# Random-feature linear attention followed by a top-2 mixture of eight experts

A Trainium2 kernel in raw Bass, and a series of changes to it. Each change is traced through the code, then its result is given.

The attention part runs eight batches of 16 units: the PE writes angles into a ring of three `ang` slots, the vector engine rounds them to whole turns, the scalar engine takes sines into `feats`, and squares are divided between vector and pool engines by `POOL_SQ`. The two banks of `misc` carry in turn the transposes, projections, key-value sums, outputs, logits and ranks, and most of a batch's tail runs inside the next batch's steps. The pool engine scatters each routed row to `routed_dram` by indirect DMA, one send per pick and tile, and a second loop of 71 tiles runs the experts. Each engine has its own instruction stream, and counted semaphores (a fixed number of increments per batch) are what order them.

## The inputs

The reference program's inputs, by name, type and shape:

~~~text
L0_attn_x: float32 [8, 512, 128]
L0_attn_proj_mat: float32 [8, 128]
L0_attn_Wq: float32 [128, 128]
L0_attn_bq: float32 [128]
L0_attn_Wk: float32 [128, 128]
L0_attn_bk: float32 [128]
L0_attn_Wv: float32 [128, 128]
L0_attn_bv: float32 [128]
L0_attn_Wo: float32 [128, 128]
L0_attn_bo: float32 [128]
L0_ffn_W1: float32 [8, 128, 512]
L0_ffn_b1: float32 [8, 512]
L0_ffn_W2: float32 [8, 512, 128]
L0_ffn_b2: float32 [8, 128]
L0_ffn_Wr: float32 [128, 8]
L0_ffn_br: float32 [8]
~~~

## The kernel

This version passes the check below. Parts that the changes do not touch are left out, as marked.

~~~python
import math
from contextlib import ExitStack
import concourse.bass as bass
from concourse import mybir
F32 = mybir.dt.float32
U32 = mybir.dt.uint32
BF16 = mybir.dt.bfloat16
F32R = mybir.dt.float32r
F16 = mybir.dt.float16
ALU = mybir.AluOpType
ACT = mybir.ActivationFunctionType
AX = mybir.AxisListType
P = 128
BATCH, LEN = 8, 512
LT = LEN // P
TILES = BATCH * LT
HEADS, DH = 16, 8
HG = 4
G = HEADS // HG
PADH = P // G
FEAT = 128
PARTS = 2
SPL = PARTS * PARTS
BO_PARTS = 3
PADW = PADH + DH
STK = SPL * G * DH
EXP, HID, HT = 8, 512, 4
UC = 1024
UNITS = 2 * HG * G * LEN // UC
HALF = UNITS // 2
RING = 3
KV_STEP = [4, 5, 6, 7, 8, 9, 10, 11]
KV_LAST = [5, 5, 6, 7, 8, 9, 10, 11]
N_WLOADS = 12
N_SETUP = 4
BO_STEPS = 10
POOL_SQ = (1, 3, 4, 6, 8, 10, 12)
TURN = 1.0 / (2.0 * math.pi * math.sqrt(DH))
MAGIC = 12582912.0
TWO_PI = 6.2831850051879883
EPS = 1e-5
KV_SCALE = 1.0 / FEAT
MAGIC_LAST = 0.5 - 1.0 / 256
TOPK = 2
ROWS = BATCH * LEN
REGION = ROWS + P
XW = P + 3
N_TILES = 72
RUN = 71
UNROLL = 8
RING_X = UNROLL
QUAD = UNROLL // 2
AHEAD = 2
SEND_LAG = 3
AT_W1, AT_B2, AT_B1 = HID, 2 * HID, 2 * HID + P
WROW = AT_B1 + HT
W_RING = 4
NOW = WROW - AT_W1
EARLY_TILES = 40
EARLY_BATCHES = 6
BIAS_E = EXP // 2
ADDS_ON_DVE = (0, 1, 2, 3, 5, 15, 16, 24, 25, 26, 27, 28, 29, 30, 31, 32)
SENDS_AT = 24
READS_AT = 4
SUMS_ON_PE = (4, 6, 7)
LAST_CUT = 3
def slot(phase, u):
    return (UNITS * phase + u) % RING
def before(u, pool):
    return sum((x in POOL_SQ) == pool for x in range(u))
def build(nc, x, proj, Wq, bq, Wk, bk, Wv, bv, Wo, bo, W1, b1, W2, b2, Wr, br,
          c_ident, c_negi, c_mask, c_iota, c_base, c_tile, c_tri, c_tok, c_pad, out):
    parts_dram = nc.dram_tensor("parts_dram", [BATCH, 2, PARTS, P, LEN], F32).ap()
    routed_dram = nc.dram_tensor("routed_dram", [(EXP + 1) * REGION, XW], F32).ap()
    expert_dram = nc.dram_tensor("expert_dram", [TOPK * ROWS + N_TILES * P, P], F32).ap()
# ... lines 76 to 78 left out
    with ctx:
        def sb(name, shape, dt=F32):
            return ctx.enter_context(nc.sbuf_tensor(name, shape, dt))
        def sem(name):
            return ctx.enter_context(nc.semaphore(name))
        ident = sb("ident", [P, P])
        negi = sb("negi", [P, P], F16)
        mask = sb("mask", [P, G])
        w_raw = sb("w_raw", [P, 4, P])
        wo_perm = sb("wo_perm", [P, P])
        wT = sb("wT", [P, 3, P])
        woT = sb("woT", [P, P])
        bqk = sb("bqk", [2, P])
        bqk_p = sb("bqk_p", [2, P])
        bqk_t = sb("bqk_t", [P, 2])
# ... lines 94 to 155 left out
        def take(n):
            free_at[0] += n
            return fflat[:, free_at[0] - n:free_at[0]]
# ... lines 159 to 174 left out
        def cut(n):
            table_at[0] += n
            return tflat[:, table_at[0] - n:table_at[0]]
# ... lines 178 to 190 left out
        ang = ctx.enter_context(nc.psum_tensor("ang", [P, 3, UC], F32))
        misc = ctx.enter_context(nc.psum_tensor("misc", [P, 2, 512], F32))
# ... lines 193 to 218 left out
        def wait(eng, name, per, b, off):
            sm = s[name] if isinstance(name, str) else name
            if isinstance(b, int):
                if per * b + off > 0:
                    eng.wait_ge(sm, per * b + off)
            else:
                eng.wait_ge(sm, b * per + off)
        def hold(eng, name, per, b, off):
            wait(eng, name, per, b, off)
            if not isinstance(b, int):
                eng.sem_inc(s["held"], 1)
# ... lines 230 to 235 left out
        def back(i, r, n):
            return (i, r - n) if r >= n else (i - 1, r - n + UNROLL)
        def dense(pads):
            return pads.rearrange("p n (a w) -> p n a w", a=HG)[:, :, :, 0:DH]
        tile8 = [P, LT, EXP]
        def sum_parts(n):
            return (slice(0, LAST_CUT), slice(LAST_CUT, LT)) if n == BATCH - 1 else (slice(0, LT),)
        def sum_at(n, part):
            bank = banks[SUMS_ON_PE.index(n) + (part.start > 0)]
            return bank[:, part.start * P:part.stop * P]
# ... lines 246 to 250 left out
        def over(v, shape):
            return v.broadcast_to(shape)
        def tile_steps(steps):
            for n in range(RUN + SEND_LAG):
                steps(n, *divmod(n, UNROLL))
# ... lines 256 to 259 left out
        def entry(engine, n):
            return nc.values_load_multi_w_load_instructions(tab_e[0:1, n:n + 1], engines=[engine], min_val=0,
                                                            max_val=EXP - 1)[1][0]
        def expert(x_e):
            return experts[:, bass.ds(x_e, 1), :].rearrange("p a n -> p (a n)")
        def sequences(body):
            for b in range(BATCH):
                body(b, b % RING)
# ... lines 268 to 271 left out
        def x_of(b):
            return x_all[:, b * LT:(b + 1) * LT, :]
        @block.sync
        def _(sp):
# ... lines 276 to 286 left out
            def write(b, side):
# ... lines 288 to 290 left out
                hold(sp, "parts_out", 32, b, 16 * side + 16)
            def read(b, side, hg):
                hold(sp, "angles", UNITS, b, HALF * side + 2 * hg + 2 - UNITS)
                rows = parts_dram[b, side].rearrange("i (d h) n -> (i d) (h n)", d=DH)
                src = rows[:, hg * G * LEN:(hg + 1) * G * LEN].rearrange("r (g n) -> r g n", g=G)
                half = PARTS * DH * G
                for j in range(PARTS):
                    sp.dma_start(stk[j * half:(j + 1) * half, side, hg, :].bitcast(F32), src).then_inc(stk_in[side][hg], 16)
            def at_unit(b, u):
                hold(sp, "angles", UNITS, b, u + 1)
            def load_x(b):
                sp.dma_start(x_of(b), x_rows[b]).then_inc(x_rows_in[b], 16)
# ... lines 303 to 386 left out
        def _(pe):
# ... lines 388 to 390 left out
            pe.transpose(raw_bank[0][:, P:P + 2], bqk_p[:, :], ident[0:2, 0:2]).then_inc(s["raw_T"], 1)
            def x_T(b, *free):
                pe.wait_ge(x_rows_in[b], 16)
                if free:
                    wait(pe, *free)
                for t in range(LT):
                    mm = pe.transpose(misc[:, 0, t * P:(t + 1) * P], x_of(b)[:, t, :], ident[:, :])
                mm.then_inc(s["xT_mm"], 1)
            def project(side, bank, b, *free):
                wait(pe, "xT_ev", 1, b, 1)
                wait(pe, *free)
                pe.matmul(misc[:, bank, :], wT[:, side, :], xT[:, :], start=True, stop=True)\
                    .then_inc(s["kq"[side] + "_mm"], 1)
            def v_product(b, bank, *free):
                wait(pe, *free)
                for t in range(LT):
                    mm = pe.matmul(misc[:, bank, t * P:(t + 1) * P], xT[:, t * P:(t + 1) * P], wT[:, 2, :],
                                   start=True, stop=True)
                mm.then_inc(s["v_mm"], 1)
# ... lines 410 to 417 left out
            def wo_turn():
                pe.wait_ge(s["pad_ok"], 2)
                pe.wait_ge(s["xT_ev"], 2)
                pe.transpose(misc[:, 0, 0:P], wo_perm[:, :], ident[:, :])
                pe.wait_ge(s["b1_in"], 16)
                pe.transpose(misc[:, 0, P:P + EXP * HT], b1_raw[:, :], ident[0:EXP * HT, 0:EXP * HT])\
                    .then_inc(s["raw_T"], 1)
            def first_heads(i):
                if i == 0:
                    pe.wait_ge(s["sel_ok"], 1)
                    pe.wait_ge(s["raw_ev"], 2)
                    pe.wait_ge(s["k_ev"], 1)
                else:
                    pe.wait_ge(s["split"], 1)
                mm = pe.matmul(sel_out, sel[:, i, :], parts[:, 0, i, :], start=(i == 0), stop=(i == PARTS - 1))
                if i == PARTS - 1:
                    mm.then_inc(s["sel_mm"], 1)
            def angles(b, ph, u):
                side, hg, half = u // HALF, u % HALF // 2, u % 2
                if b == 0 and u < 2:
# ... lines 438 to 440 left out
                elif half == 0:
                    wait(pe, stk_in[side][hg], 16 * PARTS, b, 16 * PARTS)
                wait(pe, "sines", UNITS, b, u - RING + 1)
                a = ang[:, slot(ph, u), :]
# ... lines 445 to 454 left out
                mm.then_inc(s["angles"], 1)
            def reduce_turns(b, ph, u):
                wait(pe, "rounded", UNITS, b, u + 1)
                for t in range(2):
                    mm = pe.matmul(ang[:, slot(ph, u), t * 512:(t + 1) * 512], negi[:, :],
                                   turns[:, u % 2, t * 512:(t + 1) * 512], start=False, stop=True,
                                   skip_group_check=True)
                mm.then_inc(s["reduced"], 1)
            def squared(b, u):
                wait(pe, "sq_v", UNITS - len(POOL_SQ), b, before(u + 1, False))
                wait(pe, "sq_p", len(POOL_SQ), b, before(u + 1, True))
            def kv_product(b, u, *free):
                hg, half = u // 2, u % 2
                squared(b, u)
                if u == 0:
                    wait(pe, "v_ev", 1, b, 1)
                    wait(pe, *free)
                for t in range(2):
                    for g in range(G):
                        at = (t * G + g) * FEAT
                        mm = pe.matmul(misc[32 * g:32 * g + 32, 0, 0:2 * FEAT].rearrange("p (a m) -> p a m", a=2),
                                       v_pad[:, 2 * half + t, g, hg * PADH:(hg + 1) * PADH],
                                       feats[:, u, :, at:at + FEAT],
                                       start=(u == 0 and t == 0), stop=(u == HALF - 1 and t == 1),
                                       skip_group_check=True)
                mm.then_inc(s["kvT_mm"], 1)
            def v_total(b, *free):
                wait(pe, *free)
                pe.matmul(misc[:, 1, P:P + 2], wT[:, 2, :], x_sum[:, b % 2, :], start=True, stop=True,
                          skip_group_check=True).then_inc(s["v_sum_mm"], 1)
            def kv_turn(b):
                wait(pe, "kvT_ev", 1, b, 1)
                for a in range(2):
                    mm = pe.transpose(misc[:, 0, a * P:(a + 1) * P], kvT[:, a, :], ident[:, :])
                mm.then_inc(s["kv_mm"], 1)
            def out_product(b, hg, a, *free):
                u = HALF + 2 * hg
                if a == 0:
                    wait(pe, "sines", UNITS, b, u + 2)
                else:
                    squared(b, u + 1)
                if hg == 0 and a == 0:
                    wait(pe, "kv_ev", 1, b, 1)
                    wait(pe, *free)
                for g in range(G):
                    mm = pe.matmul(misc[32 * g:32 * g + 32, 1, :], kv_pad[:, a, g, hg * PADH:(hg + 1) * PADH],
                                   feats[:, 2 * hg + g // 2, a, (g % 2) * LEN:(g % 2 + 1) * LEN],
                                   start=(hg == 0 and a == 0), stop=(hg == HG - 1 and a == 1),
                                   skip_group_check=True)
                if a == 1:
                    mm.then_inc(s["out_mm"], 1)
            def wo_product(b):
                wait(pe, "out_ev", 1, b, 1)
                pe.wait_ge(s["bo_ok"], BO_STEPS)
                pe.matmul(misc[:, 1, :].rearrange("p (t d) -> p t d", t=LT), ones_3[:, :],
                          bo_3[:, :].unsqueeze(1).broadcast_to([2 * PADH + 1, LT, P]),
                          start=True, stop=False, skip_group_check=True)
                for t in range(LT):
                    mm = pe.matmul(misc[:, 1, t * P:(t + 1) * P], outT[:, t * P:(t + 1) * P], woT[:, :],
                                   start=False, stop=(t == LT - 1), skip_group_check=True)
                mm.then_inc(s["wo_mm"], 1)
            def rows_T(b, *free):
                wait(pe, "xn_ok", 1, b, 1)
                wait(pe, *free)
                for t in range(LT):
                    mm = pe.transpose(misc[:, 1, t * P:(t + 1) * P], rows_s[:, t, 0:P], ident[:, :])
                mm.then_inc(s["xr_mm"], 1)
            def logits(b, *free):
                wait(pe, "xr_ev", 1, b, 1)
                wait(pe, *free)
                for t in range(LT):
                    mm = pe.matmul(misc[:, 1, t * EXP:(t + 1) * EXP], xr_T[:, t * P:(t + 1) * P], wr_s[:, :],
                                   start=True, stop=True)
                mm.then_inc(s["lg_mm"], 1)
            def ranks(b, *free):
                wait(pe, "picked", 1, b, 1)
                wait(pe, *free)
                o = misc[:, 1, :]
                n = LT * EXP
                pe.matmul(o[:, 0:n], tri[:, :], picks[:, :], start=True, stop=False, skip_group_check=True)
                for t in range(1, LT):
                    pe.matmul(o[:, t * EXP:n], ones_b[:, :], picks[:, 0:n - t * EXP],
                              start=False, stop=False, skip_group_check=True)
                for t in range(LT):
                    mm = pe.matmul(o[:, n:n + EXP], ones_b[:, :], picks[:, t * EXP:(t + 1) * EXP],
                                   start=False, stop=(t == LT - 1), skip_group_check=True)
                mm.then_inc(s["rk_mm"], 1)
            def bias_partial(h, *free):
                pe.wait_ge(s["w2_in"], 16 * EXP)
                pe.wait_ge(s["b1_ok"], 1)
                wait(pe, *free)
                for x_e in range(h * BIAS_E, (h + 1) * BIAS_E):
                    at = (x_e % BIAS_E) * P
                    for j in range(HT):
                        b1_col = b1_s[:, x_e * HT + j:x_e * HT + j + 1]
                        mm = pe.matmul(misc[32 * j:32 * j + 32, 0, at:at + P], b1_col.broadcast_to([P, 32]),
                                       experts[:, x_e, j * P:(j + 1) * P],
                                       start=True, stop=True, skip_group_check=True)
                mm.then_inc(s["bp_mm"], 1)
            def bias_final(h, *free):
                pe.wait_ge(s["bp_ev"], h + 1)
                wait(pe, *free)
                pe.matmul(misc[:, 1, :], part_32[:, :].broadcast_to([P, P]), bias_part[h], start=True, stop=True)\
                    .then_inc(s["b2_mm"], 1)
            def body(b, ph):
                first = isinstance(b, int) and b == 0
                last = isinstance(b, int) and b == BATCH - 1
                for u in range(UNITS):
                    angles(b, ph, u)
                    if not (first and u == 0):
                        reduce_turns(b, ph, u - 1)
                    if u == 0 and not first:
                        out_product(b - 1, 2, 0)
                    if last and u == 0:
                        bias_partial(0, "v_ev", 1, b, 1)
                    if u == 1 and not last:
                        x_T(b + 1, *(("q_ev", 1, b, 1) if first else ("v_ev", 1, b, 1)))
                    if first and u == 3:
                        wo_turn()
                    if u == 1 and not first:
                        out_product(b - 1, 2, 1)
                    if u == 2 and not first:
                        out_product(b - 1, 3, 0)
                    if u == 3 and not first:
                        out_product(b - 1, 3, 1)
                    if last and u in (6, 7):
                        bias_final(u - 6, *(("y_ok", 1, b, 0) if u == 6 else ("b2_ok", 1, 0, 1)))
                    if last and u == 2:
                        bias_partial(1, "bp_ev", 1, 0, 1)
                    for step in (k for k, at in enumerate(KV_LAST if last else KV_STEP) if at == u):
                        kv_product(b, step, *(("raw_ev", 1, b, 3) if first else ("bp_ev", 1, 0, 2) if last
                                                             else ("xT_ev", 1, b, 2)))
                    if u == 4 and not first:
                        wo_product(b - 1)
                    if u == 6 and not last:
                        project(0, 1, b + 1, *(("v_ev", 1, b, 1) if first else ("y_ok", 1, b, 0)))
                    if u == 7 and not last:
                        project(1, 1, b + 1, "k_ev", 1, b, 2)
                    if u == 8 and not first:
                        rows_T(b - 1, *(("b2_ok", 1, 0, 2) if last else ("q_ev", 1, b, 2)))
                    if u == 9:
                        v_total(b, *(("q_ev", 1, b, 2) if first else ("xr_ev", 1, b, 0)))
                        if not first:
                            logits(b - 1, "xr_ev", 1, b, 0)
                    if u == 12:
                        kv_turn(b)
                        if not first:
                            ranks(b - 1, "lg_ok", 1, b, 0)
                    if u == 13:
                        out_product(b, 0, 0, *(("q_ev", 1, b, 2) if first else ("based", 1, b, 0)))
                        out_product(b, 0, 1)
                    if u == 14:
                        out_product(b, 1, 0)
                    if u == 15:
                        out_product(b, 1, 1)
                        if not last:
                            v_product(b + 1, 0, "kv_ev", 1, b, 1)
            first_heads(0)
            v_product(0, 1, "k_ev", 0, 0, 1)
            first_heads(1)
            pe.wait_ge(s["setup"], N_SETUP)
            sequences(body)
            e = BATCH
# ... lines 618 to 633 left out
            def second_layer(i, r, x_e):
                wait(pe, "h_e", UNROLL, i, r + 1)
                wait(pe, "y_e", UNROLL, i, r - 1)
                for j in range(HT):
                    mm = pe.matmul(y_bank[r % 2][:, 0:P], hidT[:, r % 2, j * P:(j + 1) * P],
                                   expert(x_e)[:, j * P:(j + 1) * P],
                                   start=(j == 0), stop=(j == HT - 1))
                mm.then_inc(s["y_t"], 1)
            def steps(n, i, r):
# ... lines 643 to 645 left out
                    wo_product(e - 1)
                if n == 9:
                    rows_T(e - 1, "y_ok", 1, e, 0)
                if n == 11:
                    logits(e - 1, "xr_ev", 1, e, 0)
                if n == 18:
                    ranks(e - 1, "lg_ok", 1, e, 0)
                if 1 <= n <= RUN:
                    second_layer(*back(i, r, 1), of_tile[n - 1])
                if n + 2 < RUN:
                    x_turn(i, r + 2)
                if n + 1 < RUN:
                    if n + 1 == EARLY_TILES:
# ... lines 659 to 681 left out
        def _(act):
            def out_evac(b):
# ... lines 684 to 686 left out
                act.activation(outT[:, :], misc[:, 1, :], ACT.Identity, bias=c_sum[:, :]).then_inc(s["out_ev"], 1)
            def proj_evac(b, side, bank):
                wait(act, "kq"[side] + "_mm", 1, b, 1)
                wait(act, "split", 2, b, side - 1)
# ... lines 691 to 693 left out
                act.activation(qk_f[:, side, :], misc[:, bank, :], ACT.Identity,
                               bias=bqk_t[:, side:side + 1], scale=TURN).then_inc(s["kq"[side] + "_ev"], 1)
            def sines(b, ph, u):
                wait(act, "reduced", UNITS, b, u + 1)
                if u < HALF:
# ... lines 699 to 705 left out
            def rows_evac(b):
                wait(act, "xr_mm", 1, b, 1)
                act.activation(xr_T[:, :], misc[:, 1, :], ACT.Copy).then_inc(s["xr_ev"], 1)
            of_tile = []
            def bias_evac(h):
                act.wait_ge(s["bp_mm"], h + 1)
                act.wait_ge(s["v_mm"], BATCH)
                act.activation(bias_part[h], misc[:, 0, :], ACT.Copy).then_inc(s["bp_ev"], 1)
            def normalize(b):
                act.wait_ge(s["ln_shift"], 1)
# ... lines 716 to 730 left out
            act.activation(warm[:, :], zero_t[:, :], ACT.Sin)
            act.wait_ge(s["raw_ev"], 1)
            proj_evac(0, 0, 1)
            proj_evac(0, 1, 0)
            act.wait_ge(s["sel_mm"], 1)
            for half in range(2):
                at = slice(half * LEN // 2, (half + 1) * LEN // 2)
                act.activation(stk[:, 0, 0, at], sel_out[:, at], ACT.Copy).then_inc(s["sel_ev"], 1)
            def body(b, ph):
                first = isinstance(b, int) and b == 0
                last = isinstance(b, int) and b == BATCH - 1
                for u in range(UNITS):
                    if last and u in (1, 3):
                        bias_evac(u // 2)
                    if last and u == 14:
                        act.wait_ge(s["tab_ok"], 2)
                        of_tile.append(entry(mybir.EngineType.Activation, 0))
                    if u == 3 and not first:
                        out_evac(b - 1)
                    if u in (6, 7) and not last:
                        proj_evac(b + 1, u - 6, 1)
                    if u == 8 and not first:
                        rows_evac(b - 1)
                    sines(b, ph, u)
# ... lines 755 to 801 left out
        def _(dve):
            dve.memset(zero_t[:, :], 0.0).then_inc(s["consts"], 1)
            dve.memset(x_sum[:, :, :], 0.0).then_inc(s["consts"], 1)
            dve.memset(eps_t[:, :], EPS)
            dve.memset(ones_b[:, :], 1.0)
            dve.memset(half_t[:, :], -0.5)
            dve.memset(part_32[:, :], 1.0 / 32)
            def x_evac(b):
# ... lines 810 to 812 left out
                dve.tensor_scalar(xT[:, :], misc[:, 0, :], 1.0, 0.0, ALU.mult, ALU.add,
                                  accum_out=x_sum[:, b % 2, 0:1]).then_inc(s["xT_ev"], 1)
            def permuted(w, bank, col):
                dve.tensor_copy(wT[:, w, :].rearrange("p (d h) -> p d h", d=DH),
                                bank[:, col:col + P].rearrange("p (h d) -> p d h", d=DH))
# ... lines 818 to 829 left out
            permuted(0, raw_bank[0], 0)
            dve.tensor_scalar(bqk_t[:, :], raw_bank[0][:, P:P + 2], TURN, None, ALU.mult).then_inc(s["raw_ev"], 1)
            x_evac(0)
            dve.wait_ge(s["raw_T"], 2)
            permuted(1, raw_bank[1], 0)
            dve.tensor_copy(wT[:, 2, :].rearrange("p (g a d) -> p g a d", a=HG, g=G),
                            raw_bank[1][:, P:2 * P].rearrange("p (a g d) -> p g a d", a=HG, g=G))\
                .then_inc(s["raw_ev"], 1)
            n_set = [0]
            def chain(ins):
                n_set[0] += 1
                ins.then_inc(s["setup"], 1)
                dve.wait_ge(s["setup"], n_set[0])
# ... lines 843 to 853 left out
            def late_setup():
# ... lines 855 to 860 left out
                for t in range(LT):
                    dve.tensor_scalar(bv_bc[:, t, :].rearrange("p (g a d) -> p g a d", a=HG, g=G),
                                      bv_raw[:, :].rearrange("p (a g d) -> p g a d", a=HG, g=G), KV_SCALE, None,
                                      ALU.mult).then_inc(s["consts"], 1)
            def round_turns(b, ph, u):
                wait(dve, "angles", UNITS, b, u + 1)
                wait(dve, "reduced", UNITS, b, u - 1)
                dve.tensor_scalar(turns[:, u % 2, :], ang[:, slot(ph, u), :], MAGIC, -MAGIC, ALU.add, ALU.add)\
                    .then_inc(s["rounded"], 1)
            def square(b, u):
                if u % UNITS in POOL_SQ:
                    return
                wait(dve, "sines", UNITS, b, u + 1)
                f = feats[:, u % HALF, 1, :]
                dve.tensor_tensor(f, f, f, ALU.mult).then_inc(s["sq_v"], 1)
            def v_total_evac(b):
                wait(dve, "v_sum_mm", 1, b, 1)
                dve.wait_ge(s["bv_ok"], 1)
                dve.tensor_scalar(v_sum[:, :], misc[:, 1, P:P + 1], -2.0 * KV_SCALE, bv_col[:, :],
                                  ALU.mult, ALU.add).then_inc(s["v_sum_ok"], 1)
            def kvT_evac(b):
                wait(dve, "kvT_mm", HALF, b, HALF)
                wait(dve, "v_sum_ok", 1, b, 1)
                dve.tensor_scalar(kvT[:, 1, :], misc[:, 0, FEAT:2 * FEAT], 4.0, v_sum[:, :], ALU.mult, ALU.add)
                dve.tensor_copy(kvT[:, 0, :], misc[:, 0, 0:FEAT]).then_inc(s["kvT_ev"], 1)
            def kv_evac(b):
                wait(dve, "kv_mm", 1, b, 1)
                wait(dve, "out_mm", HG, b, 0)
                dve.tensor_copy(dense(kv_pad[:, :, :, :].rearrange("p a g w -> p (a g) w")),
                                misc[:, 0, 0:2 * P].rearrange("p (g a d) -> p g a d", a=HG, d=DH))\
                    .then_inc(s["kv_ev"], 1)
            def c_evac(b):
                wait(dve, "kvT_ev", 1, b, 1)
                dve.tensor_reduce(c_raw[:, :], kvT[:, 1, :], AX.X, ALU.add).then_inc(s["c_raw_ok"], 1)
                wait(dve, "c_raw_ok", 1, b, 1)
                wait(dve, "out_ev", 1, b, 0)
                dve.tensor_scalar(c_sum[:, :], c_raw[:, :], -0.5, None, ALU.mult).then_inc(s["c_ev"], 1)
            def v_evac(b, bank):
                wait(dve, "v_mm", 1, b, 1)
                dve.scalar_tensor_tensor(out=dense(v_pad[:, :, :, :].rearrange("p t g w -> p (t g) w")),
                                         in0=misc[:, bank, :].rearrange("p (g a d) -> p g a d", a=HG, d=DH),
                                         scalar=KV_SCALE,
                                         in1=bv_bc[:, :, :].rearrange("p t (g a d) -> p (t g) a d", a=HG, d=DH),
                                         op0=ALU.mult, op1=ALU.add).then_inc(s["v_ev"], 1)
            def statistics(b):
                wait(dve, "y_ok", 1, b, 1)
                for t in range(LT):
                    ins = dve.bn_stats(stats[:, t, :], y[:, t, :])
                ins.then_inc(s["ln_stat"], 1)
            def moments(b):
                hold(dve, "ln_stat", 1, b, 1)
                for t in range(LT):
                    ins = dve.bn_aggr(mv[:, t, :], stats[:, t, :])
                ins.then_inc(s["ln_aggr"], 1)
            def take_logits(b):
                wait(dve, "lg_mm", 1, b, 1)
                dve.tensor_tensor(lg[:, :, :], misc[:, 1, 0:LT * EXP].rearrange("p (t e) -> p t e", e=EXP),
                                  over(br_bc[:, :].unsqueeze(1), tile8), ALU.add).then_inc(s["lg_ok"], 1)
            def largest(b):
                hold(dve, "lg_ok", 1, b, 1)
                for t in range(LT):
                    ins = dve.max(top8[:, t, :], lg[:, t, :])
                ins.then_inc(s["top_ok"], 1)
            def which(b):
                hold(dve, "top_ok", 1, b, 1)
                for t in range(LT):
                    ins = dve.max_index(idx8[:, t, :], top8[:, t, :], lg[:, t, :])
                ins.then_inc(s["idx_ok"], 1)
            n_picks = LT * EXP
            def take_ranks(b):
                wait(dve, "rk_mm", 1, b, 1)
                wait(dve, "based", 1, b, 0)
                dve.tensor_tensor(slot_m[:, :, :], misc[:, 1, 0:n_picks].rearrange("p (t e) -> p t e", e=EXP),
                                  over(base[:, :].unsqueeze(1), tile8), ALU.add).then_inc(s["slot_ok"], 1)
            def move_base(b):
                wait(dve, "slot_ok", 1, b, 1)
                dve.tensor_tensor(base[:, :], misc[:, 1, n_picks:n_picks + EXP], base[:, :], ALU.add)\
                    .then_inc(s["based"], 1)
            def slot_numbers(b):
                wait(dve, "slotk_ok", 1, b, 1)
                with nc.allow_low_precision(reason="one whole number among zeros, kept exactly"):
                    dve.tensor_reduce(slots[:, :, :], slot_k[:, :, :, :], AX.X, ALU.add).then_inc(s["slots_ok"], 1)
            def residual(b):
                wait(dve, "wo_mm", 1, b, 1)
                dve.wait_ge(x_rows_in[b], 16)
# ... lines 946 to 948 left out
            def wo_evac():
                dve.wait_ge(s["raw_T"], 3)
                b1_T = misc[:, 0, P:P + EXP * HT]
                dve.tensor_copy(b1_s[:, :], b1_T)
                dve.tensor_scalar(experts[:, :, AT_B1:WROW], b1_T.rearrange("p (e j) -> p e j", e=EXP), -1.0, None,
                                  ALU.mult).then_inc(s["b1_ok"], 1)
                dve.tensor_copy(woT[:, :], misc[:, 0, 0:P]).then_inc(s["raw_ev"], 1)
            def bias_add(h):
                dve.wait_ge(s["b2_mm"], h + 1)
# ... lines 958 to 971 left out
            def add_shifted(dst, prev, d):
                dve.tensor_copy(dst[:, 0:d], prev[:, 0:d])
                rchain(dve.tensor_tensor(dst[:, d:EXP], prev[:, d:EXP], prev[:, 0:EXP - d], ALU.add))
# ... lines 975 to 978 left out
            def late_counts():
                dve.wait_ge(s["tab_ok"], 2)
                dve.wait_ge(s["based"], BATCH)
                dve.tensor_copy(ends_u[:, :], base[:, :]).then_inc(s["pads_at"], 1)
                counted(MAGIC_LAST)
            def late_gains():
# ... lines 985 to 987 left out
            def late_sums():
                add_shifted(cum_a, full, 1)
                add_shifted(cum_b, cum_a, 2)
            def late_sum_4():
                add_shifted(cum_a, cum_b, 4)
            late = (slice(None), slice(0, late_n))
            late_cube = [P, late_n, EXP]
            def late_ends():
                ended_by(late_n, cum_a)
            def late_experts():
                rchain(dve.tensor_reduce(e_f[late], ended[late], AX.X, ALU.add))
            def late_steps():
                rchain(dve.tensor_tensor(ended[late], ended[late], over(gain.unsqueeze(1), late_cube), ALU.mult))
            def late_starts():
                rchain(dve.tensor_reduce(start_f[late], ended[late], AX.X, ALU.add))
# ... lines 1003 to 1010 left out
                rchain(dve.scalar_tensor_tensor(out=r_l, in0=e_l, scalar=float(REGION), in1=s_l,
                                                op0=ALU.mult, op1=ALU.add))
                rchain(dve.tensor_scalar(e_w[:, EARLY_TILES:N_TILES], e_l, float(EXP - 1), None, ALU.min))
                dve.tensor_copy(tab_row[:, EARLY_TILES:N_TILES], r_l).then_inc(s["tab_ok"], 1)
                dve.tensor_copy(tab_e[:, EARLY_TILES:N_TILES], e_w[:, EARLY_TILES:N_TILES]).then_inc(s["tab_ok"], 1)
            LAST_ROUND = ((7, bias_add), (8, bias_add))
            BEFORE_ROUND = ((6, moments), (10, take_logits))
            AFTER_ROUND = ((5, residual), (10, largest), (12, take_ranks), (12, move_base))
            AFTER_SQUARE = ((5, statistics), (10, which), (13, slot_numbers))
            def body(b, ph):
                first = isinstance(b, int) and b == 0
                last = isinstance(b, int) and b == BATCH - 1
                for u in range(UNITS):
                    for step, piece in (() if first else BEFORE_ROUND):
                        if u == step:
                            piece(b - 1)
                    for step, piece in (LAST_ROUND if last else ()):
                        if u == step:
                            piece(u - LAST_ROUND[0][0])
                    if u == 10:
                        v_total_evac(b)
                    round_turns(b, ph, u)
                    if u == 11:
                        kvT_evac(b)
                    if u == 12:
                        kv_evac(b)
                    for step, piece in (() if first else AFTER_ROUND):
                        if u == step:
                            piece(b - 1)
                    if u == 14:
                        c_evac(b)
                    if not (first and u < 2):
                        square(b, u - 2)
                    for step, piece in (() if first else AFTER_SQUARE):
                        if u == step:
                            piece(b - 1)
                    if u == 1 and not last:
                        x_evac(b + 1)
                    if first and u == 1:
                        late_setup()
                        dve.wait_ge(s["v_zero"], 2)
                        dve.wait_ge(s["consts"], 2 + LT)
                        v_evac(0, 1)
                    if first and u == 3:
                        wo_evac()
                    if u == 15 and not last:
                        v_evac(b + 1, 0)
            sequences(body)
            e = BATCH
            square(e, -2)
            square(e, -1)
            LAST_PIECES = ((1, residual), (2, statistics), (3, moments), (12, take_logits), (13, largest), (14, which),
                           (19, take_ranks), (20, move_base), (22, slot_numbers))
            LATE_TABLE = ((21, late_counts), (23, late_gains), (24, late_sums), (25, late_sum_4), (25, late_ends),
# ... lines 1065 to 1107 left out
            def add_input(i, r):
                wait(dve, x_in_sem[r % RING_X], 16, i, 16)
                wait(dve, "w_ok", UNROLL, i, r + 1)
                wait(dve, "y_e", UNROLL, i, r + 1 - W_RING)
                dve.tensor_tensor(xb[:, r % W_RING, :], xg[:, r % RING_X, 0:P], w_now[:, r % W_RING, HID:HID + P],
                                  ALU.add).then_inc(s["xb_v"], 1)
# ... lines 1114 to 1138 left out
            for n in range(BATCH):
                if n in SUMS_ON_PE:
                    dve.wait_ge(s["sum_mm"], SUMS_ON_PE.index(n) + 1)
                else:
                    dve.wait_ge(y_in_sem[n], 32)
                    dve.tensor_tensor(y_back[:, n, 0, :, :], y_back[:, n, 0, :, :], y_back[:, n, 1, :, :], ALU.add)\
                        .then_inc(s["sum2"], 1)
                    dve.wait_ge(s["sum2"], sum(m not in SUMS_ON_PE for m in range(n + 1)))
                for t in range(LT):
                    ins = dve.bn_stats(stats_f[:, n, t, :], summed_rows(n, t))
# ... lines 1149 to 1161 left out
        def _(pool):
            pool.memset(v_pad[:, :, :, :], 0.0).then_inc(s["v_zero"], 1)
            pool.memset(kv_pad[:, :, :, :], 0.0).then_inc(s["v_zero"], 1)
            def square(b, u):
                if u % UNITS not in POOL_SQ:
                    return
                wait(pool, "sines", UNITS, b, u + 1)
                f = feats[:, u % HALF, 1, :]
                pool.tensor_tensor(f, f, f, ALU.mult).then_inc(s["sq_p"], 1)
            def rsqrt(per, n, base):
                wait(pool, "ln_aggr", per, n, base + 1)
                pool.tensor_tensor(rstd[:, :], mv[:, :, 1], eps_t[:, :], ALU.add).then_inc(s["ln_eps"], 1)
                wait(pool, "ln_eps", per, n, base + 1)
                pool.tensor_tensor(shift[:, :], zero_t[:, :], mv[:, :, 0], ALU.subtract)
                pool.tensor_tensor(rstd[:, :], rstd[:, :], half_t[:, :], ALU.pow).then_inc(s["ln_pow"], 1)
                wait(pool, "ln_pow", per, n, base + 1)
                pool.tensor_tensor(shift[:, :], shift[:, :], rstd[:, :], ALU.mult).then_inc(s["ln_shift"], 1)
            def deviation(b):
# ... lines 1180 to 1214 left out
            def early_counts():
                pool.wait_ge(s["split"], 2 * BATCH)
                pool.wait_ge(s["based"], EARLY_BATCHES)
                chain(pool.tensor_tensor(cnt, base[:, :], base_0[:, :], ALU.subtract))
                chain(pool.tensor_scalar(cnt, cnt, 1.0 / P, -MAGIC_LAST, ALU.mult, ALU.add))
# ... lines 1220 to 1255 left out
            EARLY_TABLE = ((3, early_counts), (5, early_sums), (7, early_ends), (8, early_starts), (12, early_table))
            def body(b, ph):
                first = isinstance(b, int) and b == 0
                last = isinstance(b, int) and b == BATCH - 1
                for u in range(UNITS):
                    if not (first and u < 2):
                        square(b, u - 2)
                    if u == 6 and not first:
                        deviation(b - 1)
                        normalize(b - 1)
                    for step, piece in (EARLY_TABLE if last else ()):
                        if u == step:
                            piece()
                    if u in (7, 9) and not last:
                        split(pool, b + 1, (u - 7) // 2)
                    if first and u == 4:
                        bo_parts()
                    if u == 11 and not first:
                        chosen(b - 1)
                    if u == 13 and not first:
                        slots_of_picks(b - 1)
                    if u in (14, 15) and not first:
                        send_rows(b - 1, u - 14)
            def chosen(b):
                hold(pool, "idx_ok", 1, b, 1)
                pool.tensor_copy(pick_no[:, :, :], idx8[:, :, 0:TOPK]).then_inc(s["no_ok"], 1)
                wait(pool, "no_ok", 1, b, 1)
                for k in range(TOPK):
                    ins = pool.tensor_tensor(hot[:, k, :, :], over(iota[:, :].unsqueeze(1), tile8),
                                             over(pick_no[:, :, k:k + 1], tile8), ALU.subtract)
                ins.then_inc(s["off_ok"], 1)
                hold(pool, "off_ok", 1, b, 1)
                pool.tensor_scalar(hot[:, :, :, :], hot[:, :, :, :], 0.0, None, ALU.is_equal).then_inc(s["hot_ok"], 1)
                wait(pool, "hot_ok", 1, b, 1)
                pool.tensor_tensor(picks[:, :], hot[:, 0, :, :].rearrange("p t e -> p (t e)"),
                                   hot[:, 1, :, :].rearrange("p t e -> p (t e)"), ALU.add).then_inc(s["picked"], 1)
                pool.tensor_tensor(rows_s[:, :, P + 2:XW], top8[:, :, 0:1], top8[:, :, 1:2], ALU.subtract)
                pool.tensor_copy(rows_s[:, :, P:P + 1], pick_no[:, :, 0:1])
                pool.tensor_scalar(rows_s[:, :, P + 1:P + 2], rows_s[:, :, P + 1:P + 2], float(LEN), None, ALU.add)\
                    .then_inc(s["meta"], 1)
            def slots_of_picks(b):
                wait(pool, "slot_ok", 1, b, 1)
                for k in range(TOPK):
                    ins = pool.tensor_tensor(slot_k[:, k, :, :], hot[:, k, :, :], slot_m[:, :, :], ALU.mult)
                ins.then_inc(s["slotk_ok"], 1)
            def send_rows(b, k, tiles=range(LT)):
                hold(pool, "slots_ok", 1, b, 1)
                hold(pool, "meta", 1, b, 1)
                for t in tiles:
                    pool.indirect_dma_start(routed_dram, bass.IndirectOffsetOnAxis(slots[:, k, t:t + 1], 0),
                                            rows_s[:, t, :], None).then_inc(s["scattered"], 16)
            sequences(body)
            square(BATCH, -2)
            square(BATCH, -1)
            def add_input(i, r):
                wait(pool, x_in_sem[r % RING_X], 16, i, 16)
                wait(pool, "w_ok", UNROLL, i, r + 1)
                wait(pool, "y_e", UNROLL, i, r + 1 - W_RING)
                pool.tensor_tensor(xb[:, r % W_RING, :], xg[:, r % RING_X, 0:P], w_now[:, r % W_RING, HID:HID + P],
                                   ALU.add).then_inc(s["xb_p"], 1)
            def steps(n, i, r):
# ... lines 1317 to 1344 left out
_INS = ["attn_x", "attn_proj_mat", "attn_Wq", "attn_bq", "attn_Wk", "attn_bk", "attn_Wv", "attn_bv", "attn_Wo",
# ... lines 1346 to 1360 left out
def kernel(**inputs):
# ... lines 1362 to 1369 left out
    for name, a in every:
        arrays[name] = a
        args.append(nc.dram_tensor(name, a.shape, _mybir.dt.from_np(a.dtype), kind="ExternalInput").ap())
    args.append(nc.dram_tensor("out", (BATCH, LEN, P), F32, kind="ExternalOutput").ap())
# ... lines 1374 to 1377 left out
~~~

## The check

Each version is built for the chip and then run in the instruction-level simulator with its race detector on. The run must end, and the outputs must be finite and agree with the reference within bounds. A version can fail by a data race (a PSUM bank conflict among them), a semaphore race, a deadlock, NaN or inf, wrong values, a read of memory that it has not written, or a refusal by the build. The simulator fills memory that was never written with NaN and refuses most reads of bytes that still belong to an earlier tile.

## Change 1, to the kernel above

~~~diff
--- before.py
+++ after.py
@@ -34,7 +34,7 @@
 N_WLOADS = 12
 N_SETUP = 4
 BO_STEPS = 10
-POOL_SQ = (1, 3, 4, 6, 8, 10, 12)
+POOL_SQ = (1, 3, 4, 6, 8, 10, 12, 14)
 TURN = 1.0 / (2.0 * math.pi * math.sqrt(DH))
 MAGIC = 12582912.0
 TWO_PI = 6.2831850051879883
@@ -1039,8 +1039,10 @@
                             piece(b - 1)
                     if u == 14:
                         c_evac(b)
-                    if not (first and u < 2):
+                    if not (first and u < 2) and u != 11:
                         square(b, u - 2)
+                    if u == 12:
+                        square(b, 9)
                     for step, piece in (() if first else AFTER_SQUARE):
                         if u == step:
                             piece(b - 1)
@@ -1307,6 +1309,7 @@
             sequences(body)
             square(BATCH, -2)
             square(BATCH, -1)
+            send_rows(BATCH - 2, 1)
             def add_input(i, r):
                 wait(pool, x_in_sem[r % RING_X], 16, i, 16)
                 wait(pool, "w_ok", UNROLL, i, r + 1)
~~~

The change gives unit 14's square to the pool engine, moves the vector engine's square of unit 9 from step 11 to step 12, and adds a `send_rows(BATCH - 2, 1)` call after the pool's loop. Two things are to be checked: whether each count awaited on `scattered` still stands for the intended rows having landed, and whether the `sq_v` and `sq_p` increments come in the order `squared` assumes.

`send_rows` ends each of its four DMAs in `.then_inc(s["scattered"], 16)` and itself waits only on `slots_ok` and `meta`. In the last batch `send_rows(b - 1, u - 14)` already sends batch 6 with `k` = 0 at step 14 and `k` = 1 at step 15, so the loop makes 7 × 8 = 56 sends, 896 counts. The added call sends batch 6 with `k` = 1 again, through the same `slots[:, k, t:t + 1]`, to the same rows of `routed_dram`. Its 64 counts stand for no new row.

The squares keep their order. At step 12 unit 10 returns, unit 9 runs, and unit 11 follows at step 13; the pool takes 14 after 12.

Between the two sets of sends the pool runs only `square(BATCH, -2)` and `square(BATCH, -1)`, which never wait on `scattered`. The Trainium skill (DMA: Bandwidth & Descriptors) says that one queue does not order two DMAs' writes; only an awaited completion semaphore does. Both sets store equal bytes, but these are unordered writes to one row, a data race, and the surplus counts remain.

Verdict: it fails with a data race.

Result: the version failed with a data race.

~~~text
RaceCondition: Single-core race (core 0)
WRITE(routed_dram) without proper synchronization with prior op WRITE(routed_dram) that updates scattered to 848, but this WRITE only waited on scattered >= 768. Both are SDMA packets (numbered per (queue, engine) ring, over the whole run, in the order their producers registered them): prior is packet #52 on SWDGE queue 0 (qPoolDynamic) engine 0; current is packet #56 on SWDGE queue 0 (qPoolDynamic) engine 0: same ring (engine 0), but no packet from #52 up to (not including) #56 carries DMB or WB, and a bit on the later packet itself orders nothing before it. Remedy: DMB or WB on the earlier p [cut]
[cut]
~~~

## Change 2, to the kernel above

~~~diff
--- before.py
+++ after.py
@@ -34,7 +34,7 @@
 N_WLOADS = 12
 N_SETUP = 4
 BO_STEPS = 10
-POOL_SQ = (1, 3, 4, 6, 8, 10, 12)
+POOL_SQ = (1, 3, 4, 6, 8, 10, 12, 14)
 TURN = 1.0 / (2.0 * math.pi * math.sqrt(DH))
 MAGIC = 12582912.0
 TWO_PI = 6.2831850051879883
@@ -1014,9 +1014,9 @@
                 dve.tensor_copy(tab_row[:, EARLY_TILES:N_TILES], r_l).then_inc(s["tab_ok"], 1)
                 dve.tensor_copy(tab_e[:, EARLY_TILES:N_TILES], e_w[:, EARLY_TILES:N_TILES]).then_inc(s["tab_ok"], 1)
             LAST_ROUND = ((7, bias_add), (8, bias_add))
-            BEFORE_ROUND = ((6, moments), (10, take_logits))
-            AFTER_ROUND = ((5, residual), (10, largest), (12, take_ranks), (12, move_base))
-            AFTER_SQUARE = ((5, statistics), (10, which), (13, slot_numbers))
+            BEFORE_ROUND = ((6, moments), (10, take_logits), (13, move_base))
+            AFTER_ROUND = ((5, residual), (10, largest))
+            AFTER_SQUARE = ((5, statistics), (10, which), (12, take_ranks), (13, slot_numbers))
             def body(b, ph):
                 first = isinstance(b, int) and b == 0
                 last = isinstance(b, int) and b == BATCH - 1
@@ -1032,8 +1032,6 @@
                     round_turns(b, ph, u)
                     if u == 11:
                         kvT_evac(b)
-                    if u == 12:
-                        kv_evac(b)
                     for step, piece in (() if first else AFTER_ROUND):
                         if u == step:
                             piece(b - 1)
@@ -1053,6 +1051,8 @@
                         v_evac(0, 1)
                     if first and u == 3:
                         wo_evac()
+                    if u == 12:
+                        kv_evac(b)
                     if u == 15 and not last:
                         v_evac(b + 1, 0)
             sequences(body)
~~~

The change gives unit 14's square to the pool engine and, on the vector engine, moves `take_ranks` and `kv_evac` later in step 12 and `move_base` to the start of step 13. Two things are to be checked: whether `out_product` leaves the ranks in `misc[:, 1, :]` intact until `move_base` has read them, and whether the waits on `kv_ev` and `based` can always be met.

At PE step 12 `ranks(b - 1, "lg_ok", 1, b, 0)` fills 40 columns of `misc[:, 1, :]`. `take_ranks` reads the first 32 after `rk_mm` reaches b; `move_base` waits for `slot_ok` at b, reads the last 8 and raises `based` to b. The PE's next write to that bank is `out_product(b, 0, 0, ...)` at step 13, behind `("based", 1, b, 0)`, a wait for b. Both reads are over by then. Batch 0 has no ranks and waits on `q_ev`.

`kv_evac(b)` raises `kv_ev` once per batch, to b + 1. On the vector engine it now stands behind `take_ranks`, whose `rk_mm` comes from PE step 12; `kv_mm` comes from `kv_turn`, earlier in that step. The `out_mm` of 4b that it awaits comes from PE step 3. `move_base` needs only the vector engine's own `slot_ok`. Before `out_product` the PE needs `rounded` for unit 12, issued ahead of `take_ranks`. None of these increments waits for that `out_product`, so no circle closes.

`squared` derives its counts from `POOL_SQ`: eight squares per engine, with 14 issued after 12 on the pool.

Verdict: it passes the check.

Result: the version passed the check.

## Change 3, on top of change 2

~~~diff
--- before.py
+++ after.py
@@ -34,7 +34,7 @@
 N_WLOADS = 12
 N_SETUP = 4
 BO_STEPS = 10
-POOL_SQ = (1, 3, 4, 6, 8, 10, 12, 14)
+POOL_SQ = (1, 3, 4, 6, 8, 10, 12)
 TURN = 1.0 / (2.0 * math.pi * math.sqrt(DH))
 MAGIC = 12582912.0
 TWO_PI = 6.2831850051879883
@@ -52,6 +52,7 @@
 QUAD = UNROLL // 2
 AHEAD = 2
 SEND_LAG = 3
+AT_RANKS = 2 * FEAT + EXP
 AT_W1, AT_B2, AT_B1 = HID, 2 * HID, 2 * HID + P
 WROW = AT_B1 + HT
 W_RING = 4
@@ -487,7 +488,7 @@
                 for a in range(2):
                     mm = pe.transpose(misc[:, 0, a * P:(a + 1) * P], kvT[:, a, :], ident[:, :])
                 mm.then_inc(s["kv_mm"], 1)
-            def out_product(b, hg, a, *free):
+            def out_product(b, hg, a):
                 u = HALF + 2 * hg
                 if a == 0:
                     wait(pe, "sines", UNITS, b, u + 2)
@@ -495,7 +496,6 @@
                     squared(b, u + 1)
                 if hg == 0 and a == 0:
                     wait(pe, "kv_ev", 1, b, 1)
-                    wait(pe, *free)
                 for g in range(G):
                     mm = pe.matmul(misc[32 * g:32 * g + 32, 1, :], kv_pad[:, a, g, hg * PADH:(hg + 1) * PADH],
                                    feats[:, 2 * hg + g // 2, a, (g % 2) * LEN:(g % 2 + 1) * LEN],
@@ -526,10 +526,10 @@
                     mm = pe.matmul(misc[:, 1, t * EXP:(t + 1) * EXP], xr_T[:, t * P:(t + 1) * P], wr_s[:, :],
                                    start=True, stop=True)
                 mm.then_inc(s["lg_mm"], 1)
-            def ranks(b, *free):
+            def ranks(b, bank, *free):
                 wait(pe, "picked", 1, b, 1)
                 wait(pe, *free)
-                o = misc[:, 1, :]
+                o = misc[:, bank, AT_RANKS:]
                 n = LT * EXP
                 pe.matmul(o[:, 0:n], tri[:, :], picks[:, :], start=True, stop=False, skip_group_check=True)
                 for t in range(1, LT):
@@ -599,16 +599,16 @@
                     if u == 12:
                         kv_turn(b)
                         if not first:
-                            ranks(b - 1, "lg_ok", 1, b, 0)
+                            ranks(b - 1, 0, "kvT_ev", 1, b, 1)
                     if u == 13:
-                        out_product(b, 0, 0, *(("q_ev", 1, b, 2) if first else ("based", 1, b, 0)))
+                        out_product(b, 0, 0)
                         out_product(b, 0, 1)
                     if u == 14:
                         out_product(b, 1, 0)
                     if u == 15:
                         out_product(b, 1, 1)
                         if not last:
-                            v_product(b + 1, 0, "kv_ev", 1, b, 1)
+                            v_product(b + 1, 0, *(("kv_ev", 1, b, 1) if first else ("based", 1, b, 0)))
             first_heads(0)
             v_product(0, 1, "k_ev", 0, 0, 1)
             first_heads(1)
@@ -649,7 +649,7 @@
                 if n == 11:
                     logits(e - 1, "xr_ev", 1, e, 0)
                 if n == 18:
-                    ranks(e - 1, "lg_ok", 1, e, 0)
+                    ranks(e - 1, 1, "lg_ok", 1, e, 0)
                 if 1 <= n <= RUN:
                     second_layer(*back(i, r, 1), of_tile[n - 1])
                 if n + 2 < RUN:
@@ -927,6 +927,8 @@
                     ins = dve.max_index(idx8[:, t, :], top8[:, t, :], lg[:, t, :])
                 ins.then_inc(s["idx_ok"], 1)
             n_picks = LT * EXP
+            def ranks_of(b):
+                return misc[:, int(b == BATCH - 1), AT_RANKS:]
             def take_ranks(b):
                 wait(dve, "rk_mm", 1, b, 1)
                 wait(dve, "based", 1, b, 0)
@@ -1030,6 +1032,8 @@
                     if u == 10:
                         v_total_evac(b)
                     round_turns(b, ph, u)
+                    if u == 12:
+                        kv_evac(b)
                     if u == 11:
                         kvT_evac(b)
                     for step, piece in (() if first else AFTER_ROUND):
@@ -1051,8 +1055,6 @@
                         v_evac(0, 1)
                     if first and u == 3:
                         wo_evac()
-                    if u == 12:
-                        kv_evac(b)
                     if u == 15 and not last:
                         v_evac(b + 1, 0)
             sequences(body)
~~~

The change returns unit 14's square to the vector engine, moves the loop's ranks to bank 0 at `AT_RANKS`, shifts the `based` wait to `v_product`, adds `ranks_of`, and puts `kv_evac` earlier. Two things are to be checked: whether `take_ranks` and `move_base` read the bank and columns that `ranks` writes, and whether `kv_ev` alone orders `out_product` after every earlier reader of `misc[:, 1, :]`.

`AT_RANKS` is 264, and the loop's `ranks(b - 1, 0, "kvT_ev", 1, b, 1)` writes columns 264 to 303 of bank 0. `take_ranks` still reads `misc[:, 1, 0:n_picks]` and `move_base` still reads `misc[:, 1, n_picks:n_picks + EXP]`; neither calls `ranks_of`. They read the wrong bank. Beside `sines`, the first `out_product` waits on `kv_ev` alone, and `kv_evac` now precedes both readers on the vector engine, so `kv_ev` does not cover their reads of bank 1 either.

An earlier collision lies in bank 0, at step 12 of batch 1, the first batch with ranks. The PE issues `kv_turn(b)`, which brings `kv_mm` to 2, then the eight matmuls of `ranks`, held only by `picked` and `kvT_ev`. The vector engine's `kv_evac(b)` follows `round_turns` at once, waits for `kv_mm` at 2 and `out_mm` at 4, and reads `misc[:, 0, 0:2 * P]`. `rk_mm` is awaited only afterwards, in `take_ranks`.

The columns differ, but the Trainium skill (PSUM — Partial Sum Buffer) makes any two engines collide per bank and quadrant. This unordered pair precedes the misread ranks on the vector queue.

Verdict: it fails with a data race.

Result: the version failed with a data race.

~~~text
PsumBankConflict: PSUM bank conflict (core 0): DVE READ(misc) and the earlier PE WRITE(misc) both use PSUM bank 6, partitions 0-31, and nothing orders them: the earlier instruction is PE instruction #335 and engine DVE is only synchronized with PE instructions through #327. Two engines may not access one 2048-byte PSUM bank within the same 32-partition quadrant at the same time, reads included and whether or not their bytes overlap (here partitions 0-127 on PE and 0-127 on DVE): the bank is one single-ported RAM per partition and the hardware does not arbitrate. On trn2 the NEFF runs to completion and NRT reports TRAINIUM_NC_ERROR_TYPE_PSUM_COLLISION (NRT_EXEC_COMPLETED_WITH_ERR, code 1004), a colliding read can return corrupted data and a colliding Activation or DVE write is mostly dropped; measured for every pairing of a PE write, an Activation read or write and a DVE read or write in one block, clean across quadrants and across banks. Order the two with a semaphore wait, or put them on different banks. (neuron-cc's scheduler fences such pairs, in a pass concourse does not run; Tile serializes the accesses to each PSUM bank.)
[cut]
~~~

## Change 4, on top of change 2

~~~diff
--- before.py
+++ after.py
@@ -34,7 +34,7 @@
 N_WLOADS = 12
 N_SETUP = 4
 BO_STEPS = 10
-POOL_SQ = (1, 3, 4, 6, 8, 10, 12, 14)
+POOL_SQ = (1, 3, 4, 6, 8, 10, 12)
 TURN = 1.0 / (2.0 * math.pi * math.sqrt(DH))
 MAGIC = 12582912.0
 TWO_PI = 6.2831850051879883
@@ -463,12 +463,11 @@
             def squared(b, u):
                 wait(pe, "sq_v", UNITS - len(POOL_SQ), b, before(u + 1, False))
                 wait(pe, "sq_p", len(POOL_SQ), b, before(u + 1, True))
-            def kv_product(b, u, *free):
+            def kv_product(b, u):
                 hg, half = u // 2, u % 2
                 squared(b, u)
                 if u == 0:
                     wait(pe, "v_ev", 1, b, 1)
-                    wait(pe, *free)
                 for t in range(2):
                     for g in range(G):
                         at = (t * G + g) * FEAT
@@ -479,8 +478,9 @@
                                        skip_group_check=True)
                 mm.then_inc(s["kvT_mm"], 1)
             def v_total(b, *free):
+                wait(pe, "xT_ev", 1, b, 1)
                 wait(pe, *free)
-                pe.matmul(misc[:, 1, P:P + 2], wT[:, 2, :], x_sum[:, b % 2, :], start=True, stop=True,
+                pe.matmul(misc[:, 0, 2 * FEAT:2 * FEAT + 2], wT[:, 2, :], x_sum[:, b % 2, :], start=True, stop=True,
                           skip_group_check=True).then_inc(s["v_sum_mm"], 1)
             def kv_turn(b):
                 wait(pe, "kvT_ev", 1, b, 1)
@@ -582,8 +582,10 @@
                     if last and u == 2:
                         bias_partial(1, "bp_ev", 1, 0, 1)
                     for step in (k for k, at in enumerate(KV_LAST if last else KV_STEP) if at == u):
-                        kv_product(b, step, *(("raw_ev", 1, b, 3) if first else ("bp_ev", 1, 0, 2) if last
-                                                             else ("xT_ev", 1, b, 2)))
+                        if step == 0:
+                            v_total(b, *(("raw_ev", 1, b, 3) if first else ("bp_ev", 1, 0, 2) if last
+                                         else ("xT_ev", 1, b, 2)))
+                        kv_product(b, step)
                     if u == 4 and not first:
                         wo_product(b - 1)
                     if u == 6 and not last:
@@ -592,10 +594,8 @@
                         project(1, 1, b + 1, "k_ev", 1, b, 2)
                     if u == 8 and not first:
                         rows_T(b - 1, *(("b2_ok", 1, 0, 2) if last else ("q_ev", 1, b, 2)))
-                    if u == 9:
-                        v_total(b, *(("q_ev", 1, b, 2) if first else ("xr_ev", 1, b, 0)))
-                        if not first:
-                            logits(b - 1, "xr_ev", 1, b, 0)
+                    if u == 9 and not first:
+                        logits(b - 1, "xr_ev", 1, b, 0)
                     if u == 12:
                         kv_turn(b)
                         if not first:
@@ -876,7 +876,7 @@
             def v_total_evac(b):
                 wait(dve, "v_sum_mm", 1, b, 1)
                 dve.wait_ge(s["bv_ok"], 1)
-                dve.tensor_scalar(v_sum[:, :], misc[:, 1, P:P + 1], -2.0 * KV_SCALE, bv_col[:, :],
+                dve.tensor_scalar(v_sum[:, :], misc[:, 0, 2 * FEAT:2 * FEAT + 1], -2.0 * KV_SCALE, bv_col[:, :],
                                   ALU.mult, ALU.add).then_inc(s["v_sum_ok"], 1)
             def kvT_evac(b):
                 wait(dve, "kvT_mm", HALF, b, HALF)
@@ -1027,9 +1027,9 @@
                     for step, piece in (LAST_ROUND if last else ()):
                         if u == step:
                             piece(u - LAST_ROUND[0][0])
-                    if u == 10:
+                    round_turns(b, ph, u)
+                    if u == 9:
                         v_total_evac(b)
-                    round_turns(b, ph, u)
                     if u == 11:
                         kvT_evac(b)
                     for step, piece in (() if first else AFTER_ROUND):
~~~

The change returns unit 14's square to the vector engine, issues `v_total` just before the first `kv_product` into bank 0, and evacuates it at step 9. Two things are to be checked: whether `v_total` writes `misc[:, 0, :]` only after its earlier contents are read and before any `kv_product` sum opens, and whether its columns stay intact until `v_total_evac` reads them.

`v_total` now writes columns 256 and 257 of `misc[:, 0, :]`. In batch 0 it waits for `raw_ev` at 3, the last copy of `wo_evac`; in middle batches for `xT_ev` at b + 2, raised by `x_evac(b + 1)`; in the last for `bp_ev` at 2, raised by `bias_evac`. Those are the bank's last earlier readers, and `kv_product` for step 0 follows in the PE's program order, in which matmuls complete. The first place holds.

Every `kv_product` writes columns 0 to 255, and the first one's `start` clears written-bits, not data, so the two columns keep their value. But `v_total_evac` reads them at vector step 9, behind `round_turns`, which waits for `angles` at 10 in batch 0; it adds only `v_sum_mm` and `bv_ok`. On the PE, `kv_product(b, 5)` follows that `angles` call, since `KV_STEP[5]` is 9. Its squares need three counts from each engine, the vector's third issued at step 7.

Nothing orders that matmul against the read; `kvT_mm` is awaited first at step 11. The Trainium skill (PSUM — Partial Sum Buffer) calls simultaneous access to one bank and quadrant a collision, whichever bytes are touched.

Verdict: it fails with a data race.

Result: the version failed with a data race.

~~~text
PsumBankConflict: PSUM bank conflict (core 0): DVE READ(misc) and the earlier PE WRITE(misc) both use PSUM bank 6, partitions 0-31, and nothing orders them: the earlier instruction is PE instruction #108 and engine DVE is only synchronized with PE instructions through #101. Two engines may not access one 2048-byte PSUM bank within the same 32-partition quadrant at the same time, reads included and whether or not their bytes overlap (here partitions 0-31 on PE and 0-127 on DVE): the bank is one single-ported RAM per partition and the hardware does not arbitrate. On trn2 the NEFF runs to completion and NRT reports TRAINIUM_NC_ERROR_TYPE_PSUM_COLLISION (NRT_EXEC_COMPLETED_WITH_ERR, code 1004), a colliding read can return corrupted data and a colliding Activation or DVE write is mostly dropped; measured for every pairing of a PE write, an Activation read or write and a DVE read or write in one block, clean across quadrants and across banks. Order the two with a semaphore wait, or put them on different banks. (neuron-cc's scheduler fences such pairs, in a pass concourse does not run; Tile serializes the accesses to each PSUM bank.)
[cut]
~~~
